# A change to a kernel

A Trainium2 kernel in raw Bass. Each change is traced through the code before it is run; then its result is given, and at the end why.

## The inputs

The reference program's inputs, by name, type and shape:

~~~text
x: float32 [2, 1024, 256]
cond_1024: float32 [2, 256]
L0_cond_weight: float32 [256, 256]
L0_ffn_w_gate: float32 [704, 256]
L0_ffn_w_up: float32 [704, 256]
L0_ffn_w_down: float32 [256, 704]
L1_cond_Wk: float32 [256, 768]
L1_cond_Wr: float32 [256, 768]
L1_ffn_router_w: float32 [32, 256]
L1_ffn_router_b: float32 [32]
L1_ffn_weights1: float32 [32, 256, 64]
L1_ffn_bias1: float32 [32, 64]
L1_ffn_weights2: float32 [32, 64, 256]
L1_ffn_bias2: float32 [32, 256]
~~~

## The kernel

This version passes the check below.

~~~python
from contextlib import ExitStack
import concourse.bass as bass
from concourse import mybir
ALU = mybir.AluOpType
ACT = mybir.ActivationFunctionType
AX = mybir.AxisListType
F32 = mybir.dt.float32
F16 = mybir.dt.float16
BF16 = mybir.dt.bfloat16
I32 = mybir.dt.int32
P = 128
QB = 16
W_SCALE = 32.0
H_SCALE = 16.0
GATE_SCALE = W_SCALE * H_SCALE
def build(nc, x, xt, condt, w_mod, w_gu, w_down, wk, wr, router, router_b, w1, b1, w2, b2, out):
    CH, _, KD, _ = xt.shape
    B = condt.shape[2]
    D = KD * P
    STEPS = P // B
    GU = w_gu.shape[1]
    FF = GU * 64
    KF = (FF + P - 1) // P
    FR = FF - (KF - 1) * P
    G3 = wk.shape[2]
    E = router.shape[2]
    HID = w1.shape[2]
    NB = HID // P
    GRP = 4
    WQ = GU * D + KD * FF
    with ExitStack() as ctx:
        def sb(name, shape, dt=F32):
            return ctx.enter_context(nc.sbuf_tensor(name, shape, dt))
        def bank(name):
            return ctx.enter_context(nc.psum_tensor(name, [P, 512], F32))
        def sem(name):
            return ctx.enter_context(nc.semaphore(name))
        gates = ctx.enter_context(nc.psum_tensor("gates", [P, 3, 512], F32))
        gate_f, gate_o, gate_g = gates[:, 0], gates[:, 1], gates[:, 2]
        turn_a, turn_b = bank("turn_a"), bank("turn_b")
        mm_a, mm_b, mm_c = bank("mm_a"), bank("mm_b"), bank("mm_c")
        wq_in = sb("wq_in", [P, WQ])
        wq_v = sb("wq_v", [P, WQ])
        wq_t = sb("wq_t", [P, WQ])
        wq_c = sb("wq_c", [P, WQ])
        wgu_t = sb("wgu_t", [P, KD, GU * P])
        wdown_t = sb("wdown_t", [P, KF, D])
        wmod = sb("wmod", [P, KD, D])
        wmod2 = sb("wmod2", [P, KD, D])
        wk_s = sb("wk_s", [P, KD, G3])
        wr_s = sb("wr_s", [P, KD, G3])
        wr_hi = sb("wr_hi", [P, KD, G3], F16)
        wr_lo = sb("wr_lo", [P, KD, G3], F16)
        router_s = sb("router_s", [P, KD, E])
        rb_s = sb("rb_s", [1, E])
        w1_s = sb("w1_s", [P, KD, HID])
        b1_s = sb("b1_s", [P, NB])
        w2_s = sb("w2_s", [P, NB, D])
        b2_s = sb("b2_s", [E, D])
        ident = sb("ident", [P, P])
        ones = sb("ones", [P, P])
        zeros = sb("zeros", [P, 512], F16)
        spread = sb("spread", [E, HID], BF16)
        spread_a = sb("spread_a", [E, HID], BF16)
        iota_m = sb("iota_m", [P, E])
        cond_s = sb("cond_s", [P, KD, B])
        ys = sb("ys", [P, KD, B])
        ys2 = sb("ys2", [P, KD, B])
        ys2_b = sb("ys2_b", [P, KD, B, STEPS])
        dvar = sb("dvar", [P, D])
        dsq = sb("dsq", [P, D])
        dinv = sb("dinv", [P, D])
        dtmp = sb("dtmp", [P, D])
        demod = sb("demod", [P, D])
        x_s = sb("x_s", [P, D])
        xt_s = sb("xt_s", [P, KD, P])
        xm = sb("xm", [P, KD, P])
        o_s = sb("o_s", [P, D])
        oq = sb("oq", [P, D])
        oq_t = sb("oq_t", [P, KD, P])
        sig = sb("sig", [P, FF])
        gs = sb("gs", [P, FF])
        hh = sb("hh", [P, FF])
        hq = sb("hq", [P, FF])
        hq_t = sb("hq_t", [P, KF, P])
        q_amax = sb("q_amax", [P, WQ // QB])
        q_inv = sb("q_inv", [P, WQ // QB])
        q_scale = sb("q_scale", [P, WQ // QB])
        q_v = sb("q_v", [P, FF])
        q_c = sb("q_c", [P, FF])
        q_t = sb("q_t", [P, FF])
        x1 = sb("x1", [P, D])
        x1_t = sb("x1_t", [P, KD, P])
        x1_prev = sb("x1_prev", [P, D])
        xp = sb("xp", [P, 3, STEPS * KD * B])
        h16 = sb("h16", [P, 2, 2, KD, B], F16)
        fold0 = sb("fold0", [P, 2, 4 * KD * B + 4])
        fold1 = sb("fold1", [P, 4 * KD * B + 4])
        so = sb("so", [P, KD * B])
        tc = sb("tc", [P, KD * B])
        hist = sb("hist", [P, STEPS, KD, B])
        ht = sb("ht", [P, KD, P])
        top = sb("top", [P, 1])
        cand = sb("cand", [P, E])
        first = sb("first", [P, 1])
        onehot = sb("onehot", [P, E])
        oh_t = sb("oh_t", [E, P])
        oh_tb = sb("oh_tb", [E, P], BF16)
        hid = sb("hid", [P, 2, GRP, P])
        hidm = sb("hidm", [P, 2, GRP, P])
        y_s = sb("y_s", [P, D])
        in_wq, in_mod, in_rec, in_moe = sem("in_wq"), sem("in_mod"), sem("in_rec"), sem("in_moe")
        in_x = sem("in_x")
        consts = sem("consts")
        setup_v = sem("setup_v")
        setup_pe = sem("setup_pe")
        setup_act = sem("setup_act")
        wq_turned, wq_kept = sem("wq_turned"), sem("wq_kept")
        chain, moe_chain = sem("chain"), sem("moe_chain")
        xm_ready, mod_done = sem("xm_ready"), sem("mod_done")
        oq_ready, oq_turned, oqt_ready = sem("oq_ready"), sem("oq_turned"), sem("oqt_ready")
        gu_done, sig_ready = sem("gu_done"), sem("sig_ready")
        hq_ready, hq_turned, hqt_ready = sem("hq_ready"), sem("hq_turned"), sem("hqt_ready")
        down_done, x1_ready, x1_turned, x1t_ready = (sem("down_done"), sem("x1_ready"),
                                                    sem("x1_turned"), sem("x1t_ready"))
        xp_done, xp_ready, seeded = sem("xp_done"), sem("xp_ready"), sem("seeded")
        g_done, f_done, o_done = sem("g_done"), sem("f_done"), sem("o_done")
        f_ready, o_ready, tc_ready = sem("f_ready"), sem("o_ready"), sem("tc_ready")
        c_ready, hi_ready, h_ready, lo_ready = sem("c_ready"), sem("hi_ready"), sem("h_ready"), sem("lo_ready")
        ht_ready, logits_done, top_ready = sem("ht_ready"), sem("logits_done"), sem("top_ready")
        oh_turned, oht_ready = sem("oh_turned"), sem("oht_ready")
        hid_done, hid_ready, hidm_ready = sem("hid_done"), sem("hid_ready"), sem("hidm_ready")
        y_done, y_ready, y_free = sem("y_done"), sem("y_ready"), sem("y_free")
        block = ctx.enter_context(nc.Block())
        CHAIN = 35
        C0 = 22
        MOE_CHAIN = 3
        SEED = 4
        NQ = NB // GRP
        gu_tiles = [(n, min(4, GU - n)) for n in range(0, GU, 4)]
        gu_banks = (mm_a, mm_b, mm_c)
        hid_banks = ((mm_b, mm_c), (mm_b, mm_c), (mm_a, turn_a), (mm_b, mm_c))
        @block.sync
        def _(sp):
            sp.dma_start(wq_in[:, :GU * D], w_gu.rearrange("p j d -> p (j d)")).then_inc(in_wq, 16)
            sp.dma_start(wq_in[:, GU * D:], w_down.rearrange("p j d -> p (j d)")).then_inc(in_wq, 16)
            sp.dma_start(x_s[:], x[0]).then_inc(in_x, 16)
            sp.dma_start(xt_s[:], xt[0]).then_inc(in_x, 16)
            sp.wait_ge(x1_ready, 1)
            sp.dma_start(x_s[:], x[1]).then_inc(in_x, 16)
            sp.dma_start(xt_s[:], xt[1]).then_inc(in_x, 16)
            with sp.Fori(0, CH) as c:
                sp.wait_ge(y_ready, c + 1)
                before = sp.snap((c + (CH - 1)) % CH)
                sp.dma_start(out[bass.ds(before, 1)].rearrange("a p d -> (a p) d"), y_s[:]).then_inc(y_free, 16)
                sp.wait_ge(x1_ready, c + 2)
                after = sp.snap((c + 2) % CH)
                sp.dma_start(x_s[:], x[bass.ds(after, 1)].rearrange("a p d -> (a p) d")).then_inc(in_x, 16)
                sp.dma_start(xt_s[:], xt[bass.ds(after, 1)].rearrange("a p k t -> (a p) k t")).then_inc(in_x, 16)
            sp.wait_ge(y_ready, CH + 1)
            sp.dma_start(out[CH - 1], y_s[:]).then_inc(y_free, 16)
            sp.wait_ge(in_x, 32 * (CH + 2))
            sp.wait_ge(y_free, 16 * (CH + 2))
        @block.gpsimd
        def _(pool):
            pool.dma_start(cond_s[:], condt).then_inc(in_mod, 16)
            pool.dma_start(wmod[:], w_mod).then_inc(in_mod, 16)
            pool.dma_start(wr_s[:], wr).then_inc(in_rec, 16)
            pool.dma_start(wk_s[:], wk).then_inc(in_rec, 16)
            pool.dma_start(router_s[:], router).then_inc(in_moe, 16)
            pool.dma_start(rb_s[:], router_b).then_inc(in_moe, 16)
            pool.dma_start(w1_s[:], w1).then_inc(in_moe, 16)
            pool.dma_start(b1_s[:], b1).then_inc(in_moe, 16)
            pool.dma_start(w2_s[:], w2).then_inc(in_moe, 16)
            pool.dma_start(b2_s[:], b2).then_inc(in_moe, 16)
            pool.memset(ones[:], 1.0).then_inc(consts, 1)
            pool.memset(spread_a[:], 1.0).then_inc(consts, 1)
            pool.iota(iota_m[:], pattern=[[1, E]], base=-E, channel_multiplier=0,
                      allow_small_or_imprecise_dtypes=True).then_inc(consts, 1)
            pool.wait_ge(consts, 3)
            pool.affine_select(out=ident[:], in_=ones[:], pattern=[[1, P]], compare_op=ALU.is_equal,
                               fill=0.0, base=0, channel_multiplier=-1).then_inc(consts, 1)
            pool.affine_select(out=spread[:], in_=spread_a[:], pattern=[[1, HID]], compare_op=ALU.is_ge,
                               fill=0.0, base=0, channel_multiplier=-(HID // E)).then_inc(consts, 1)
            pool.wait_ge(consts, 5)
            pool.affine_select(out=spread_a[:], in_=spread[:], pattern=[[-1, HID]], compare_op=ALU.is_ge,
                               fill=0.0, base=HID // E - 1, channel_multiplier=HID // E).then_inc(consts, 1)
        @block.tensor
        def _(pe):
            pe.wait_ge(consts, 6)
            pe.wait_ge(setup_v, 1)
            for b_ in (gate_g, gate_f, gate_o):
                pe.matmul(b_[:], zeros[:, :P], zeros[:], start=True, stop=True).then_inc(setup_pe, 1)
            pe.wait_ge(setup_v, 4)
            for k in range(KD):
                mm = pe.matmul(turn_b[:, :D], ys2_b[:, k].rearrange("p b t -> p (b t)"), wmod2[:, k],
                               start=(k == 0), stop=(k == KD - 1))
            mm.then_inc(setup_pe, 1)
            pe.wait_ge(setup_v, 5)
            n = 0
            for j in range(GU):
                tb = (turn_a, mm_a)[n % 2]
                if n >= 2:
                    pe.wait_ge(wq_kept, n - 1)
                for k in range(KD):
                    mm = pe.transpose(tb[:, k * P:(k + 1) * P], wq_c[:, j * D + k * P:j * D + (k + 1) * P], ident[:])
                mm.then_inc(wq_turned, 1)
                n += 1
            for f in range(KF):
                tb = (turn_a, mm_a)[n % 2]
                rows = P if f < KF - 1 else FR
                pe.wait_ge(wq_kept, n - 1)
                for k in range(KD):
                    off = GU * D + k * FF + f * P
                    mm = pe.transpose(tb[:rows, k * P:(k + 1) * P], wq_c[:, off:off + rows], ident[:])
                mm.then_inc(wq_turned, 1)
                n += 1
            pe.wait_ge(wq_kept, n)
            pe.wait_ge(in_rec, 32)
            pe.wait_ge(in_moe, 96)
            def modulated(n):
                pe.wait_ge(xm_ready, n + 1)
                for k in range(KD):
                    mm = pe.matmul(mm_a[:, :D], xm[:, k], wmod[:, k], start=(k == 0), stop=(k == KD - 1))
                mm.then_inc(mod_done, 1)
            def turn_oq(n):
                pe.wait_ge(oq_ready, n + 1)
                for k in range(KD):
                    mm = pe.transpose(turn_a[:, k * P:(k + 1) * P], oq[:, k * P:(k + 1) * P], ident[:])
                mm.then_inc(oq_turned, 1)
            def gate_up(n, i, k):
                if i == 0 and k == 0:
                    pe.wait_ge(oqt_ready, n + 1)
                (n0, w), bk = gu_tiles[i], gu_banks[i]
                mm = pe.matmul(bk[:, :w * P], oq_t[:, k], wgu_t[:, k, n0 * P:(n0 + w) * P],
                               start=(k == 0), stop=(k == KD - 1))
                if k == KD - 1:
                    mm.then_inc(gu_done, 1)
            def turn_hq(n):
                pe.wait_ge(hq_ready, n + 1)
                for f in range(KF):
                    rows = P if f < KF - 1 else FR
                    tb = (turn_a, mm_b)[f // 4]
                    mm = pe.transpose(tb[:rows, (f % 4) * P:(f % 4 + 1) * P], hq[:, f * P:f * P + rows], ident[:])
                mm.then_inc(hq_turned, 1)
            def down(n, part):
                if part == 0:
                    pe.wait_ge(hqt_ready, n + 1)
                for f in range(2 * part, 2 * part + 2):
                    rows = P if f < KF - 1 else FR
                    mm = pe.matmul(mm_a[:, :D], hq_t[:rows, f], wdown_t[:rows, f], start=(f == 0), stop=(f == KF - 1))
                if part == KF // 2 - 1:
                    mm.then_inc(down_done, 1)
            def turn_x1(n):
                pe.wait_ge(x1_ready, n + 1)
                for k in range(KD):
                    mm = pe.transpose(turn_a[:, k * P:(k + 1) * P], x1[:, k * P:(k + 1) * P], ident[:])
                mm.then_inc(x1_turned, 1)
            def x_product(n, g):
                if g == 0:
                    pe.wait_ge(x1t_ready, n + 1)
                bk = (mm_a[:, :D], mm_a[:, D:], mm_b[:, :D])[g]
                for m in range(KD):
                    for k in range(KD):
                        mm = pe.matmul(bk[:, m * P:(m + 1) * P], wk_s[:, k, g * D + m * P:g * D + (m + 1) * P],
                                       x1_t[:, k], start=(k == 0), stop=(k == KD - 1))
                if g >= 1:
                    mm.then_inc(xp_done, 1)
            def recurrent(c, s):
                col = s * KD * B
                st = c * STEPS + s
                def part(bk, g, w, piece):
                    for m in range(KD):
                        for k in range(KD):
                            mm = pe.matmul(bk[:, col + m * B:col + (m + 1) * B],
                                           w[:, k, g * D + m * P:g * D + (m + 1) * P],
                                           h16[:, s % 2, piece, k], start=False, stop=True, skip_group_check=True)
                    return mm
                if s % SEED == 0:
                    pe.wait_ge(seeded, c * (STEPS // SEED) + s // SEED + 1)
                pe.wait_ge(hi_ready, st + 1)
                part(gate_g, 2, wr_hi, 0)
                part(gate_g, 2, wr_lo, 0)
                part(gate_f, 0, wr_hi, 0)
                part(gate_f, 0, wr_lo, 0)
                pe.wait_ge(lo_ready, st + 1)
                part(gate_g, 2, wr_hi, 1).then_inc(g_done, 1)
                part(gate_f, 0, wr_hi, 1).then_inc(f_done, 1)
                part(gate_o, 1, wr_hi, 0)
                part(gate_o, 1, wr_lo, 0)
                part(gate_o, 1, wr_hi, 1).then_inc(o_done, 1)
            def route(m):
                pe.wait_ge(ht_ready, m + 1)
                for k in range(KD):
                    pe.matmul(turn_a[:, :E], ht[:, k], router_s[:, k], start=(k == 0), stop=False)
                pe.matmul(turn_a[:, :E], ones[:1, :], rb_s[:], start=False, stop=True).then_inc(logits_done, 1)
            def turn_onehot(m):
                pe.wait_ge(top_ready, m + 1)
                pe.transpose(turn_a[:E, :P], onehot[:], ident[:]).then_inc(oh_turned, 1)
            def out_bias(m):
                pe.wait_ge(oht_ready, m + 1)
                pe.matmul(turn_b[:, :D], oh_t[:], b2_s[:], start=True, stop=False, skip_group_check=True)
            def first(m, q, part):
                hb, mb = hid_banks[q]
                blocks = (range(2), range(2, 3), range(3, 4))[part]
                if part == 0:
                    for j in range(GRP):
                        b0 = (q * GRP + j) * P
                        pe.matmul(mb[:, j * P:(j + 1) * P], spread_a[:, b0:b0 + P], oh_tb[:], start=True, stop=True)
                for j in blocks:
                    b0 = (q * GRP + j) * P
                    for k in range(KD):
                        mm = pe.matmul(hb[:, j * P:(j + 1) * P], w1_s[:, k, b0:b0 + P], ht[:, k],
                                       start=(k == 0), stop=(k == KD - 1))
                if part == 2:
                    mm.then_inc(hid_done, 1)
            def second(m, q, part):
                if part == 0:
                    pe.wait_ge(hidm_ready, m * NQ + q + 1)
                for j in range(2 * part, 2 * part + 2):
                    b0 = q * GRP + j
                    mm = pe.matmul(turn_b[:, :D], hidm[:, q % 2, j], w2_s[:, b0], start=False, stop=(b0 == NB - 1),
                                   skip_group_check=True)
                if q == NQ - 1 and part == 1:
                    mm.then_inc(y_done, 1)
            def background(c, s):
                n = c + 1
                if s == 2:
                    route(c)
                elif s == 3:
                    modulated(n)
                elif s == 6:
                    turn_onehot(c)
                elif s == 8:
                    out_bias(c)
                elif s in (9, 10, 11):
                    first(c, 0, s - 9)
                elif s == 14:
                    turn_oq(n)
                elif 16 <= s < 22:
                    if s == 16:
                        pe.wait_ge(hidm_ready, c * NQ + 1)
                    gate_up(n, (s - 16) // 2, s % 2)
                elif s in (22, 23):
                    second(c, 0, s - 22)
                elif s in (25, 26, 27):
                    if s == 25:
                        pe.wait_ge(chain, C0 + n * CHAIN + 21)
                    first(c, 1, s - 25)
                elif s in (28, 29, 30):
                    first(c, 2, s - 28)
                elif s in (31, 32):
                    second(c, 1, s - 31)
                elif s in (33, 34, 35):
                    first(c, 3, s - 33)
                elif s in (36, 37):
                    second(c, 2, s - 36)
                elif s in (41, 42):
                    second(c, 3, s - 41)
                elif s == 43:
                    turn_hq(n)
                elif s in (46, 47, 48):
                    down(n, s - 46)
                elif s == 50:
                    turn_x1(n)
                elif s in (53, 54, 55):
                    x_product(n, s - 53)
            modulated(0)
            turn_oq(0)
            for i in range(len(gu_tiles)):
                for k in range(KD):
                    gate_up(0, i, k)
            turn_hq(0)
            for part in range(KF // 2):
                down(0, part)
            turn_x1(0)
            for g in range(3):
                x_product(0, g)
            with pe.Fori(0, CH) as c:
                for s in range(STEPS):
                    recurrent(c, s)
                    background(c, s)
            route(CH)
            turn_onehot(CH)
            out_bias(CH)
            for q in range(NQ):
                if q in (1, 3):
                    pe.wait_ge(hidm_ready, CH * NQ + (q + 1) // 2)
                for part in range(3):
                    first(CH, q, part)
                if q >= 1:
                    second(CH, q - 1, 0)
                    second(CH, q - 1, 1)
            second(CH, NQ - 1, 0)
            second(CH, NQ - 1, 1)
        @block.scalar
        def _(act):
            act.wait_ge(setup_v, 5)
            act.activation(dsq[:], dvar[:], ACT.Sqrt).then_inc(setup_act, 1)
            n = 0
            for j in range(GU):
                tb = (turn_a, mm_a)[n % 2]
                act.wait_ge(wq_turned, n + 1)
                act.activation(wgu_t[:, :, j * P:(j + 1) * P], tb[:, :D].rearrange("p (k r) -> p k r", k=KD),
                               ACT.Copy).then_inc(wq_kept, 1)
                n += 1
            for f in range(KF):
                tb = (turn_a, mm_a)[n % 2]
                rows = P if f < KF - 1 else FR
                act.wait_ge(wq_turned, n + 1)
                act.activation(wdown_t[:rows, f], tb[:rows, :D], ACT.Copy).then_inc(wq_kept, 1)
                n += 1
            def keep_oq(n):
                act.wait_ge(oq_turned, n + 1)
                act.activation(oq_t[:].rearrange("p k t -> p (k t)"), turn_a[:, :D], ACT.Copy).then_inc(oqt_ready, 1)
            def sigmoid(n, i):
                (n0, w), bk = gu_tiles[i], gu_banks[i]
                act.wait_ge(gu_done, 3 * n + i + 1)
                act.activation(sig[:, n0 * 64:(n0 + w) * 64].rearrange("p (j r) -> p j r", r=64),
                               bk[:, :w * P].rearrange("p (j r) -> p j r", r=P)[:, :, :64],
                               ACT.Sigmoid).then_inc(sig_ready, 1)
            def keep_hq(n, part):
                if part == 0:
                    act.wait_ge(hq_turned, n + 1)
                    act.activation(hq_t[:, :4].rearrange("p f t -> p (f t)"), turn_a[:], ACT.Copy)
                else:
                    act.activation(hq_t[:, 4], mm_b[:, :P], ACT.Copy)
                    act.activation(hq_t[:FR, 5], mm_b[:FR, P:2 * P], ACT.Copy).then_inc(hqt_ready, 1)
            def keep_x1(n):
                act.wait_ge(x1_turned, n + 1)
                act.activation(x1_t[:].rearrange("p k t -> p (k t)"), turn_a[:, :D], ACT.Copy).then_inc(x1t_ready, 1)
            def keep_xp(n, g):
                act.wait_ge(xp_done, 2 * n + max(g, 1))
                src = (mm_a[:, :D], mm_a[:, D:], mm_b[:, :D])[g]
                act.activation(xp[:, g].rearrange("p (t m b) -> p m b t", t=STEPS, m=KD),
                               src.rearrange("p (m b t) -> p m b t", m=KD, b=B), ACT.Copy,
                               scale=GATE_SCALE).then_inc(xp_ready, 1)
            def gate_functions(c, s):
                col, w = s * KD * B, KD * B
                st = c * STEPS + s
                act.wait_ge(g_done, st + 1)
                act.activation(fold0[:, s % 2, 4:4 + 4 * w].rearrange("p (a b) -> p a b", b=4)[:, :, 0:2],
                               gate_g[:, col:col + w].unsqueeze(2).to_broadcast([P, w, 2]),
                               ACT.Tanh, scale=1.0 / GATE_SCALE)
                act.wait_ge(f_done, st + 1)
                act.activation(fold1[:, 4:4 + 4 * w:4], gate_f[:, col:col + w], ACT.Sigmoid,
                               scale=1.0 / GATE_SCALE).then_inc(f_ready, 1)
                act.wait_ge(o_done, st + 1)
                act.activation(so[:], gate_o[:, col:col + w], ACT.Sigmoid, scale=1.0 / GATE_SCALE).then_inc(o_ready, 1)
                act.wait_ge(c_ready, st + 1)
                act.activation(tc[:], fold0[:, (s + 1) % 2, 3:3 + 4 * w:4], ACT.Tanh).then_inc(tc_ready, 1)
            def keep_onehot(m):
                act.wait_ge(oh_turned, m + 1)
                act.activation(oh_tb[:], turn_a[:E, :P], ACT.Copy)
                act.activation(oh_t[:], turn_a[:E, :P], ACT.Copy).then_inc(oht_ready, 1)
            def hidden(m, q, part):
                hb = hid_banks[q][0]
                if part == 0:
                    act.wait_ge(hid_done, m * NQ + q + 1)
                for j in range(2 * part, 2 * part + 2):
                    b0 = q * GRP + j
                    a = act.activation(hid[:, q % 2, j], hb[:, j * P:(j + 1) * P], ACT.Relu, bias=b1_s[:, b0:b0 + 1])
                if part == 1:
                    a.then_inc(hid_ready, 1)
            def background(c, s):
                n = c + 1
                if s == 7:
                    keep_onehot(c)
                elif s in (12, 13):
                    hidden(c, 0, s - 12)
                elif s == 15:
                    keep_oq(n)
                elif s in (18, 20, 22):
                    sigmoid(n, (s - 18) // 2)
                elif s in (28, 29):
                    hidden(c, 1, s - 28)
                elif s in (31, 32):
                    hidden(c, 2, s - 31)
                elif s in (36, 37):
                    hidden(c, 3, s - 36)
                elif s in (44, 45):
                    keep_hq(n, s - 44)
                elif s == 51:
                    keep_x1(n)
                elif s in (57, 58, 59):
                    keep_xp(n, s - 57)
            keep_oq(0)
            for i in range(len(gu_tiles)):
                sigmoid(0, i)
            keep_hq(0, 0)
            keep_hq(0, 1)
            keep_x1(0)
            for g in range(3):
                keep_xp(0, g)
            with act.Fori(0, CH) as c:
                for s in range(STEPS):
                    gate_functions(c, s)
                    background(c, s)
            keep_onehot(CH)
            for q in range(NQ):
                hidden(CH, q, 0)
                hidden(CH, q, 1)
        @block.vector
        def _(v):
            def quantise(k, src, dst, mag, half, whole, nb, base):
                w = nb * QB
                def blocks(t):
                    return t[:, :w].rearrange("p (n q) -> p n q", q=QB)
                def spread_out(t):
                    return t[:, :nb].unsqueeze(2).to_broadcast([P, nb, QB])
                v.wait_ge(chain, base + (k - 1 if 6 <= k <= 11 else k))
                if k == 0:
                    v.tensor_reduce(q_amax[:, :nb], blocks(src), AX.X, ALU.max, apply_absolute_value=True).then_inc(chain, 1)
                elif k == 1:
                    v.tensor_scalar(q_scale[:, :nb], q_amax[:, :nb], 1.0 / 6.0, 1e-12, ALU.mult, ALU.max).then_inc(chain, 1)
                elif k == 2:
                    v.reciprocal(q_inv[:, :nb], q_scale[:, :nb]).then_inc(chain, 1)
                elif k == 3:
                    v.tensor_tensor(blocks(src), blocks(src), spread_out(q_inv), ALU.mult).then_inc(chain, 1)
                elif k == 4:
                    v.tensor_scalar(mag[:, :w].bitcast(I32), src[:, :w].bitcast(I32), 2 ** 31 - 1, None,
                                    ALU.bitwise_and).then_inc(chain, 1)
                elif k == 5:
                    v.tensor_scalar(half[:, :w], mag[:, :w], 0.25, None, ALU.is_gt).then_inc(chain, 1)
                elif k == 6:
                    v.tensor_scalar(whole[:, :w], mag[:, :w], 5.0, 2.0, ALU.is_gt, ALU.mult).then_inc(chain, 1)
                elif k <= 11:
                    acc = half if k % 2 == 1 else whole
                    mid = (0.75, 3.5, 1.25, 2.5, 1.75)[k - 7]
                    v.scalar_tensor_tensor(acc[:, :w], mag[:, :w], mid, acc[:, :w], ALU.is_gt, ALU.add).then_inc(chain, 1)
                elif k == 12:
                    v.scalar_tensor_tensor(mag[:, :w], whole[:, :w], 2.0, half[:, :w], ALU.mult, ALU.add).then_inc(chain, 1)
                elif k == 13:
                    v.scalar_tensor_tensor(mag[:, :w].bitcast(I32), src[:, :w].bitcast(I32), -2 ** 31,
                                           mag[:, :w].bitcast(I32), ALU.bitwise_and, ALU.bitwise_or).then_inc(chain, 1)
                else:
                    return v.scalar_tensor_tensor(blocks(dst), blocks(mag), 0.5, spread_out(q_scale), ALU.mult, ALU.mult)
            v.memset(zeros[:], 0.0).then_inc(setup_v, 1)
            v.memset(fold0[:], 0.0)
            v.memset(y_s[:], 0.0).then_inc(y_free, 16)
            v.memset(hist[:], 0.0)
            v.memset(ht[:], 0.0)
            v.memset(x1_prev[:], 0.0)
            v.memset(fold1[:], 1.0).then_inc(chain, 1)
            v.wait_ge(chain, 1)
            v.memset(fold1[:, 2::4], 0.0)
            v.wait_ge(in_mod, 32)
            v.tensor_scalar(ys[:], cond_s[:], D ** -0.5, None, ALU.mult).then_inc(setup_v, 1)
            v.wait_ge(setup_v, 2)
            v.tensor_tensor(ys2[:], ys[:], ys[:], ALU.mult).then_inc(setup_v, 1)
            v.tensor_tensor(wmod2[:], wmod[:], wmod[:], ALU.mult)
            v.wait_ge(setup_v, 3)
            v.tensor_copy(ys2_b[:], ys2[:].unsqueeze(3).to_broadcast([P, KD, B, STEPS])).then_inc(setup_v, 1)
            v.tensor_copy(fold0[:, 0, 3:3 + 4 * KD * B:4], cond_s[:].rearrange("p k b -> p (k b)"))
            v.tensor_scalar(h16[:, 0, 0], cond_s[:], H_SCALE, None, ALU.mult).then_inc(hi_ready, 1)
            v.wait_ge(hi_ready, 1)
            v.scalar_tensor_tensor(h16[:, 0, 1], cond_s[:], H_SCALE, h16[:, 0, 0], ALU.mult,
                                   ALU.subtract).then_inc(lo_ready, 1)
            v.wait_ge(in_rec, 32)
            v.tensor_scalar(wr_hi[:], wr_s[:], W_SCALE, None, ALU.mult).then_inc(chain, 1)
            v.wait_ge(chain, 2)
            v.scalar_tensor_tensor(wr_lo[:], wr_s[:], W_SCALE, wr_hi[:], ALU.mult, ALU.subtract)
            v.wait_ge(in_wq, 32)
            for k in range(14):
                quantise(k, wq_in, wq_c, wq_v, wq_c, wq_t, WQ // QB, 2)
            quantise(14, wq_in, wq_c, wq_v, wq_c, wq_t, WQ // QB, 2).then_inc(chain, 1)
            v.wait_ge(setup_pe, 4)
            v.tensor_scalar(dvar[:], turn_b[:, :D], 1e-8, None, ALU.add).then_inc(setup_v, 1)
            v.wait_ge(setup_act, 1)
            v.reciprocal(dinv[:], dsq[:]).then_inc(chain, 1)
            v.wait_ge(chain, 18)
            v.tensor_tensor(dtmp[:], dinv[:], dinv[:], ALU.mult).then_inc(chain, 1)
            v.wait_ge(chain, 19)
            v.tensor_tensor(dtmp[:], dtmp[:], dvar[:], ALU.mult).then_inc(chain, 1)
            v.wait_ge(chain, 20)
            v.tensor_scalar(dtmp[:], dtmp[:], -0.5, 1.5, ALU.mult, ALU.add).then_inc(chain, 1)
            v.wait_ge(chain, 21)
            v.tensor_tensor(demod[:], dinv[:], dtmp[:], ALU.mult).then_inc(chain, 1)
            def modulate(n):
                v.wait_ge(in_x, 32 * (n + 1))
                v.tensor_tensor(xm[:].rearrange("p k (b t) -> p (k b) t", b=B),
                                xt_s[:].rearrange("p k (b t) -> p (k b) t", b=B),
                                ys[:].rearrange("p k b -> p (k b)").unsqueeze(2).to_broadcast([P, KD * B, STEPS]),
                                ALU.mult).then_inc(xm_ready, 1)
            def demodulate(n):
                v.wait_ge(mod_done, n + 1)
                v.tensor_tensor(o_s[:], mm_a[:, :D], demod[:], ALU.mult).then_inc(chain, 1)
            def quantise_o(n, k):
                last = quantise(k, o_s, oq, q_v, q_c, q_t, D // QB, C0 + n * CHAIN + 1)
                if k == 14:
                    last.then_inc(oq_ready, 1)
            def swiglu(n, i):
                k0 = C0 + n * CHAIN + 15
                (n0, w), bk = gu_tiles[i], gu_banks[i]
                f = slice(n0 * 64, (n0 + w) * 64)
                both = bk[:, :w * P].rearrange("p (j r) -> p j r", r=P)
                v.wait_ge(sig_ready, 3 * n + i + 1)
                v.tensor_tensor(gs[:, f].rearrange("p (j r) -> p j r", r=64), both[:, :, :64],
                                sig[:, f].rearrange("p (j r) -> p j r", r=64), ALU.mult).then_inc(chain, 1)
                v.wait_ge(chain, k0 + 2 * i + 1)
                v.tensor_tensor(hh[:, f].rearrange("p (j r) -> p j r", r=64), both[:, :, 64:],
                                gs[:, f].rearrange("p (j r) -> p j r", r=64), ALU.mult).then_inc(chain, 1)
            def quantise_h(n, k):
                last = quantise(k, hh, hq, q_v, q_c, q_t, FF // QB, C0 + n * CHAIN + 21)
                if k == 14:
                    last.then_inc(hq_ready, 1)
            def residual(n):
                v.wait_ge(down_done, n + 1)
                v.tensor_tensor(x1[:], mm_a[:, :D], x_s[:], ALU.add).then_inc(x1_ready, 1)
            def seed(s):
                w = KD * B
                v.tensor_copy(gates[:, :, s * w:(s + SEED) * w], xp[:, :, s * w:(s + SEED) * w]).then_inc(seeded, 1)
            def cell(c, s):
                w = KD * B
                st = c * STEPS + s
                v.wait_ge(f_ready, st + 1)
                v.tensor_tensor_scan(fold0[:, (s + 1) % 2, 0:4 * w], fold0[:, s % 2, 2:2 + 4 * w],
                                     fold1[:, 2:2 + 4 * w], 0.0, ALU.subtract, ALU.mult).then_inc(c_ready, 1)
                if s % SEED == 0:
                    v.wait_ge(o_ready, st + 1)
                    if s + SEED == STEPS:
                        v.wait_ge(xp_ready, 3 * (c + 2))
                    seed((s + SEED) % STEPS)
                v.wait_ge(tc_ready, st + 1)
                nxt = h16[:, (s + 1) % 2]
                v.scalar_tensor_tensor(nxt[:, 0].rearrange("p k b -> p (k b)"), so[:], H_SCALE, tc[:],
                                       ALU.mult, ALU.mult).then_inc(hi_ready, 1)
                v.scalar_tensor_tensor(hist[:, s].rearrange("p k b -> p (k b)"), so[:], H_SCALE, tc[:],
                                       ALU.mult, ALU.mult).then_inc(h_ready, 1)
                v.wait_ge(h_ready, st + 1)
                v.tensor_tensor(nxt[:, 1], hist[:, s], nxt[:, 0], ALU.subtract).then_inc(lo_ready, 1)
            def states(t0, t1):
                op = None
                for k in range(KD):
                    op = v.tensor_scalar(ht[:, k].rearrange("p (b t) -> p b t", b=B)[:, :, t0:t1],
                                         hist[:, t0:t1, k].rearrange("p t b -> p b t"), 1.0 / H_SCALE, None, ALU.mult)
                return op
            def route(m, k):
                k0 = m * MOE_CHAIN
                if k == 0:
                    v.wait_ge(logits_done, m + 1)
                    v.tensor_reduce(top[:], turn_a[:, :E], AX.X, ALU.max).then_inc(moe_chain, 1)
                    v.wait_ge(moe_chain, k0 + 1)
                    v.scalar_tensor_tensor(cand[:], turn_a[:, :E], top[:, 0:1], iota_m[:], ALU.is_equal,
                                           ALU.mult).then_inc(moe_chain, 1)
                else:
                    v.wait_ge(moe_chain, k0 + 2)
                    v.tensor_reduce(first[:], cand[:], AX.X, ALU.min).then_inc(moe_chain, 1)
                    v.wait_ge(moe_chain, k0 + 3)
                    v.tensor_scalar(onehot[:], iota_m[:], first[:, 0:1], None, ALU.is_equal).then_inc(top_ready, 1)
            def mask(m, q):
                v.wait_ge(hid_ready, m * NQ + q + 1)
                v.tensor_tensor(hidm[:, q % 2].rearrange("p j t -> p (j t)"), hid_banks[q][1][:],
                                hid[:, q % 2].rearrange("p j t -> p (j t)"), ALU.mult).then_inc(hidm_ready, 1)
            def finish(m):
                v.wait_ge(y_done, m + 1)
                v.wait_ge(y_free, 16 * (m + 1))
                v.scalar_tensor_tensor(y_s[:], turn_b[:, :D], 0.0, x1_prev[:], ALU.max, ALU.add).then_inc(y_ready, 1)
            def background(c, s):
                n = c + 1
                if s == 0:
                    states(3 * STEPS // 4, STEPS).then_inc(ht_ready, 1)
                elif s == 1:
                    modulate(n)
                elif s in (3, 4):
                    route(c, s - 3)
                elif s == 5:
                    demodulate(n)
                elif 6 <= s < 13:
                    for k in ((0, 1), (2, 3), (4, 5, 6), (7, 8), (9, 10), (11, 12), (13, 14))[s - 6]:
                        quantise_o(n, k)
                elif s == 14:
                    mask(c, 0)
                elif s in (19, 21, 23):
                    swiglu(n, (s - 19) // 2)
                elif s in (30, 33, 38):
                    mask(c, {30: 1, 33: 2, 38: 3}[s])
                elif 24 <= s < 41:
                    slots = [t for t in range(24, 41) if t not in (30, 33, 38)]
                    for k in ((0,), (1, 2), (3,), (4,), (5, 6), (7,), (8,), (9,), (10,), (11,), (12,), (13,), (14,), ())[slots.index(s)]:
                        quantise_h(n, k)
                elif s == 44:
                    finish(c)
                elif s == 46:
                    v.tensor_copy(x1_prev[:], x1[:])
                elif s == 48:
                    states(0, 3 * STEPS // 4)
                elif s == 49:
                    residual(n)
            modulate(0)
            demodulate(0)
            for k in range(15):
                quantise_o(0, k)
            for i in range(len(gu_tiles)):
                swiglu(0, i)
            for k in range(15):
                quantise_h(0, k)
            residual(0)
            v.wait_ge(xp_ready, 3)
            seed(0)
            with v.Fori(0, CH) as c:
                for s in range(STEPS):
                    cell(c, s)
                    background(c, s)
            states(3 * STEPS // 4, STEPS).then_inc(ht_ready, 1)
            route(CH, 0)
            route(CH, 1)
            for q in range(NQ):
                mask(CH, q)
            finish(CH)
def kernel(**inputs):
    import numpy as np
    import concourse.bacc as bacc
    from concourse.bass_utils import run_bass_kernel_spmd
    a = {k: np.ascontiguousarray(v) for k, v in inputs.items()}
    x = a["x"]
    B, S, D = x.shape
    CH, T = S * B // P, P // B
    KD = D // P
    xc = x.reshape(B, CH, T, D).transpose(1, 0, 2, 3).reshape(CH, P, D)
    FF = a["L0_ffn_w_gate"].shape[0]
    gu = np.concatenate([a["L0_ffn_w_gate"].reshape(FF // 64, 64, D), a["L0_ffn_w_up"].reshape(FF // 64, 64, D)], axis=1)
    E, _, H = a["L1_ffn_weights1"].shape
    def halves(w):
        return w.reshape(KD, P, -1).transpose(1, 0, 2)
    laid = {
        "x": xc,
        "xt": xc.transpose(0, 2, 1).reshape(CH, KD, P, P).transpose(0, 2, 1, 3),
        "condt": halves(a["cond_1024"].T),
        "w_mod": halves(a["L0_cond_weight"]),
        "w_gu": gu.transpose(1, 0, 2),
        "w_down": halves(a["L0_ffn_w_down"]),
        "wk": halves(a["L1_cond_Wk"]),
        "wr": halves(a["L1_cond_Wr"]),
        "router": halves(a["L1_ffn_router_w"].T),
        "router_b": a["L1_ffn_router_b"].reshape(1, E),
        "w1": halves(a["L1_ffn_weights1"].transpose(1, 0, 2).reshape(D, E * H)),
        "b1": a["L1_ffn_bias1"].reshape(E * H // P, P).T,
        "w2": a["L1_ffn_weights2"].reshape(E * H // P, P, D).transpose(1, 0, 2),
        "b2": a["L1_ffn_bias2"],
    }
    laid = {k: np.ascontiguousarray(v) for k, v in laid.items()}
    nc = bacc.Bacc("TRN2", target_bir_lowering=False, num_devices=1)
    args = [nc.dram_tensor(f"in_{k}", v.shape, mybir.dt.from_np(v.dtype), kind="ExternalInput").ap() for k, v in laid.items()]
    args.append(nc.dram_tensor("out", (CH, P, D), F32, kind="ExternalOutput").ap())
    build(nc, *args)
    r = run_bass_kernel_spmd(nc, [{f"in_{k}": v for k, v in laid.items()}], core_ids=[0])
    got = r.results[0]["out"]
    return got.reshape(CH, B, T, D).transpose(1, 0, 2, 3).reshape(B, S, D)
~~~

## The check

Each version is built for the chip and then run in the instruction-level simulator with its race detector on. The run must end, and the outputs must be finite and agree with the reference within bounds. A version can fail by a data race, a semaphore race, a deadlock, NaN or inf, wrong values, a read of memory that it has not written, or a refusal by the build. The simulator fills memory that was never written with NaN and refuses most reads of bytes that still belong to an earlier tile. The race detector takes semaphore waits and drains, with what follows from them, as order. Queue order serves between TensorE's matmuls and transposes, except in the row-tile case below; on another engine it does not order a compute instruction's write after an earlier compute instruction's read, whatever the distance. It also counts as data races, when nothing orders them, two engines on one PSUM bank and 32-partition quadrant, reads included; two matmuls from different row tiles of one tiling mode into one bank and quadrant; and two Pool instructions in which different Q7 cores both read or both write the same 16 partitions, the cores being counted from each operand's start partition. A wait on an engine's compute instruction covers its earlier compute instructions. Most reads of SBUF or PSUM bytes last written under another tensor's name are refused, padding included.

## Change 1, to the kernel above

~~~diff
--- before.py
+++ after.py
@@ -7,6 +7,7 @@
 F32 = mybir.dt.float32
 F16 = mybir.dt.float16
 BF16 = mybir.dt.bfloat16
+F32R = mybir.dt.float32r
 I32 = mybir.dt.int32
 P = 128
 QB = 16
@@ -48,6 +49,8 @@
         wmod = sb("wmod", [P, KD, D])
         wmod2 = sb("wmod2", [P, KD, D])
         wk_s = sb("wk_s", [P, KD, G3])
+        wk_r = sb("wk_r", [P, KD, G3], F32R); junk = 0
+        xy = sb("xy", [P, D], F32R)
         wr_s = sb("wr_s", [P, KD, G3])
         wr_hi = sb("wr_hi", [P, KD, G3], F16)
         wr_lo = sb("wr_lo", [P, KD, G3], F16)
@@ -90,7 +93,7 @@
         q_c = sb("q_c", [P, FF])
         q_t = sb("q_t", [P, FF])
         x1 = sb("x1", [P, D])
-        x1_t = sb("x1_t", [P, KD, P])
+        x1_t = sb("x1_t", [P, KD, P], F32R)
         x1_prev = sb("x1_prev", [P, D])
         xp = sb("xp", [P, 3, STEPS * KD * B])
         h16 = sb("h16", [P, 2, 2, KD, B], F16)
@@ -112,6 +115,8 @@
         in_wq, in_mod, in_rec, in_moe = sem("in_wq"), sem("in_mod"), sem("in_rec"), sem("in_moe")
         in_x = sem("in_x")
         consts = sem("consts")
+        probe = sem("probe")
+        probe2 = sem("probe2")
         setup_v = sem("setup_v")
         setup_pe = sem("setup_pe")
         setup_act = sem("setup_act")
@@ -146,6 +151,16 @@
             sp.dma_start(wq_in[:, GU * D:], w_down.rearrange("p j d -> p (j d)")).then_inc(in_wq, 16)
             sp.dma_start(x_s[:], x[0]).then_inc(in_x, 16)
             sp.dma_start(xt_s[:], xt[0]).then_inc(in_x, 16)
+            sp.dma_start(cond_s[:], condt).then_inc(in_mod, 16)
+            sp.dma_start(wmod[:], w_mod).then_inc(in_mod, 16)
+            sp.dma_start(wr_s[:], wr).then_inc(in_rec, 16)
+            sp.dma_start(wk_s[:], wk).then_inc(in_rec, 16)
+            sp.dma_start(router_s[:], router).then_inc(in_moe, 16)
+            sp.dma_start(rb_s[:], router_b).then_inc(in_moe, 16)
+            sp.dma_start(w1_s[:], w1).then_inc(in_moe, 16)
+            sp.dma_start(b1_s[:], b1).then_inc(in_moe, 16)
+            sp.dma_start(w2_s[:], w2).then_inc(in_moe, 16)
+            sp.dma_start(b2_s[:], b2).then_inc(in_moe, 16)
             sp.wait_ge(x1_ready, 1)
             sp.dma_start(x_s[:], x[1]).then_inc(in_x, 16)
             sp.dma_start(xt_s[:], xt[1]).then_inc(in_x, 16)
@@ -163,21 +178,14 @@
             sp.wait_ge(y_free, 16 * (CH + 2))
         @block.gpsimd
         def _(pool):
-            pool.dma_start(cond_s[:], condt).then_inc(in_mod, 16)
-            pool.dma_start(wmod[:], w_mod).then_inc(in_mod, 16)
-            pool.dma_start(wr_s[:], wr).then_inc(in_rec, 16)
-            pool.dma_start(wk_s[:], wk).then_inc(in_rec, 16)
-            pool.dma_start(router_s[:], router).then_inc(in_moe, 16)
-            pool.dma_start(rb_s[:], router_b).then_inc(in_moe, 16)
-            pool.dma_start(w1_s[:], w1).then_inc(in_moe, 16)
-            pool.dma_start(b1_s[:], b1).then_inc(in_moe, 16)
-            pool.dma_start(w2_s[:], w2).then_inc(in_moe, 16)
-            pool.dma_start(b2_s[:], b2).then_inc(in_moe, 16)
             pool.memset(ones[:], 1.0).then_inc(consts, 1)
             pool.memset(spread_a[:], 1.0).then_inc(consts, 1)
             pool.iota(iota_m[:], pattern=[[1, E]], base=-E, channel_multiplier=0,
                       allow_small_or_imprecise_dtypes=True).then_inc(consts, 1)
             pool.wait_ge(consts, 3)
+            pool.wait_ge(in_rec, 32)
+            pool.wait_ge(chain, 2)
+            pool.tensor_tensor(xy[:], wr_s[:,0,:D], wk_r[:,0,:D].bitcast(F32), ALU.subtract).then_inc(probe,1)
             pool.affine_select(out=ident[:], in_=ones[:], pattern=[[1, P]], compare_op=ALU.is_equal,
                                fill=0.0, base=0, channel_multiplier=-1).then_inc(consts, 1)
             pool.affine_select(out=spread[:], in_=spread_a[:], pattern=[[1, HID]], compare_op=ALU.is_ge,
@@ -217,6 +225,7 @@
                 n += 1
             pe.wait_ge(wq_kept, n)
             pe.wait_ge(in_rec, 32)
+            pe.wait_ge(probe, 1)
             pe.wait_ge(in_moe, 96)
             def modulated(n):
                 pe.wait_ge(xm_ready, n + 1)
@@ -262,7 +271,7 @@
                 bk = (mm_a[:, :D], mm_a[:, D:], mm_b[:, :D])[g]
                 for m in range(KD):
                     for k in range(KD):
-                        mm = pe.matmul(bk[:, m * P:(m + 1) * P], wk_s[:, k, g * D + m * P:g * D + (m + 1) * P],
+                        mm = pe.matmul(bk[:, m * P:(m + 1) * P], wk_r[:, k, g * D + m * P:g * D + (m + 1) * P],
                                        x1_t[:, k], start=(k == 0), stop=(k == KD - 1))
                 if g >= 1:
                     mm.then_inc(xp_done, 1)
@@ -557,8 +566,9 @@
             v.scalar_tensor_tensor(h16[:, 0, 1], cond_s[:], H_SCALE, h16[:, 0, 0], ALU.mult,
                                    ALU.subtract).then_inc(lo_ready, 1)
             v.wait_ge(in_rec, 32)
-            v.tensor_scalar(wr_hi[:], wr_s[:], W_SCALE, None, ALU.mult).then_inc(chain, 1)
-            v.wait_ge(chain, 2)
+            v.tensor_copy(wk_r[:], wk_s[:]).then_inc(chain,1)
+            v.tensor_scalar(wr_hi[:], wr_s[:], W_SCALE, None, ALU.mult).then_inc(probe2, 1)
+            v.wait_ge(probe2, 1)
             v.scalar_tensor_tensor(wr_lo[:], wr_s[:], W_SCALE, wr_hi[:], ALU.mult, ALU.subtract)
             v.wait_ge(in_wq, 32)
             for k in range(14):
@@ -740,7 +750,7 @@
         "b2": a["L1_ffn_bias2"],
     }
     laid = {k: np.ascontiguousarray(v) for k, v in laid.items()}
-    nc = bacc.Bacc("TRN2", target_bir_lowering=False, num_devices=1)
+    nc = bacc.Bacc("TRN2", target_bir_lowering=False, num_devices=1, dynamic_dma_scratch_size=1024)
     args = [nc.dram_tensor(f"in_{k}", v.shape, mybir.dt.from_np(v.dtype), kind="ExternalInput").ap() for k, v in laid.items()]
     args.append(nc.dram_tensor("out", (CH, P, D), F32, kind="ExternalOutput").ap())
     build(nc, *args)
~~~

### Trace

1. The diff, hunk by hunk.
 - A name `F32R` is added.
 - `wk_r` [P, KD, G3] in F32R, `xy` [P, D] in F32R and an unused `junk` are added.
 - `x1_t` changes from F32 to F32R.
 - Semaphores `probe` and `probe2` are added.
 - Ten input DMAs move from the gpsimd queue to the sync queue, with the same targets and semaphores.
 - Pool loses those DMAs. It gains waits on `in_rec` 32 and `chain` 2, and a `tensor_tensor` into `xy` that increments `probe`.
 - TensorE gains `pe.wait_ge(probe, 1)`.
 - `x_product` reads `wk_r` instead of `wk_s`.
 - VectorE copies `wk_s` to `wk_r` with the `chain` increment. `wr_hi` now increments `probe2`, and `wr_lo` waits on it.
 - `dynamic_dma_scratch_size=1024` is passed to Bacc.

2. Shapes. `mm_a[:, :D]` and `mm_a[:, D:]` each take D columns of 512, so D = 256 and KD = 2. The slots run to s = 59, which fits STEPS = 64 and B = 2. The six `f` blocks with a partial last one and three `gu_tiles` fit GU = 11, FF = 704 and FR = 64. `wk` has G3 = 768. The four `hid_banks` give NB = 16 and HID = 2048.

3. Space. The four `wq_*` buffers of 4224 floats take 67584 bytes. `w1_s` and `w2_s` take 32768, and the whole old list, with E = 32, comes to about 209160 bytes per partition. The Trainium skill's SBUF page gives 224 KiB active less a 16 KiB descriptor scratch, which is 212992 bytes. `wk_r` adds 2·768·4 = 6144 and `xy` adds 1024, giving about 216328. That exceeds the old limit, but the scratch argument is cut to 1024. If that sets the carveout in bytes, about 228352 bytes are left. The margin is then about 12 KB, so the sum fits.

4. Does the smaller scratch starve a software-generated DMA? Every DMA in the gpsimd block is removed, and the remaining DMAs are all `sp.dma_start`. The skill's DMA page places the descriptor rings on the GpSimd path only. No transfer casts: the DMA destinations `cond_s`, `wmod`, `wr_s`, `wk_s` and the rest keep F32. Closed.

5. Do the moved DMAs wait on something that waits on them? They are issued before `sp.wait_ge(x1_ready, 1)`, with no wait ahead of them. `in_mod` reaches 32, `in_rec` 32 and `in_moe` 96, since two, two and six transfers at 16 are present. Each consumer waits for the full total (32, 32, 96), so interleaved partial increments cannot satisfy a wait early.

6. `chain` by hand. `fold1`'s memset gives 1. The next increment is now `v.tensor_copy(wk_r[:], wk_s[:]).then_inc(chain,1)`, which gives 2. Then `quantise(0…)` waits for base 2 + 0 and makes it 3, and k = 14 makes it 17. `dinv` makes 18 and the code waits for 18. The last setup operation makes 22 = C0. One increment replaced one increment, so no later count moves. Every increment comes from VectorE.

7. Are `wr_hi` to `wr_lo` and their readers ordered? `wr_hi` increments `probe2` to 1 and `v.wait_ge(probe2, 1)` stands before `wr_lo`, which reads it. TensorE reads both in `recurrent` after waits such as `hi_ready` and `seeded`. `seeded` follows on VectorE long after these writes, and a wait covers the earlier instructions of that engine. Ordered.

8. The Pool instruction. It reads `wr_s[:,0,:D]`, landed by `in_rec` 32. It reads `wk_r[:,0,:D].bitcast(F32)`, written by VectorE under that name and covered by `chain` 2. The element size stays 4, so the bitcast keeps the shape [128, 256]. All operands are in SBUF and start at partition 0, so each core serves its own 16 partitions. `xy` has no reader and no second writer.

9. Deadlock? TensorE waits for `consts` 6, which now sits behind Pool's wait on `chain` 2. VectorE reaches `chain` 2 through `in_mod`, `setup_v` 2 and 3, `hi_ready` 1 and `in_rec` 32. All of those are its own increments or DMAs. It first needs TensorE at `setup_pe` 4, later. There is no cycle.

10. `wk_r` into TensorE. `pe.wait_ge(probe, 1)` follows Pool's instruction, which itself waited for `chain` 2, so the copy precedes every `x_product`. `x1_t` is written by `keep_x1` and guarded by `x1t_ready` n + 1. The next write follows `x1_turned`, which TensorE signals after the previous product. No new race. Both operands of the matmul are F32R and the output is an F32 bank. Both were produced by instructions with an F32R output, not by a bare reinterpretation. The moving width is 128, and two `k` passes use `start` then `stop`.

11. What happens to the values? The copies into `wk_r` and `x1_t` convert to float32r. The DMA page says a float32r destination always counts as a cast, so a full-width fp32 product is not assured. The Trainium skill does not say how many mantissa bits survive. The product feeds `xp`, scaled by `GATE_SCALE`, and seeds every gate of all 64 steps.

12. Sensitivity of that path. The unchanged kernel carries the recurrent weights and state as high and low fp16 parts with three products, which is near fp32 accuracy. The state then enters `route`, where `top` is a maximum and `ALU.is_equal` chooses one expert. A shift of order 1e-4 in a logit changes nothing for most tokens, yet a token whose two best logits nearly tie takes another expert entirely. Its output row is then finite but far off. The errors also pass through `cell` from step to step. The FP4 rounding in `quantise` lies before this product and is untouched.

13. Weighing. Order, counts, space and deadlock all close, the riskiest new access being TensorE's read of `wk_r`, closed by `pe.wait_ge(probe, 1)`. What is left is reduced precision on the gate inputs, which is possible rather than certain to break the bounds. It depends on the rounding of float32r and on near ties in the routing. The forecast leans slightly towards finite values that miss the reference. A pass is nearly as likely.

Verdict before the run: it gives wrong values (chance of passing: 46 in 100).

### Result

The version passed the check.

## Why change 1 passed

A near version failed with a semaphore race:

~~~text
SemaphoreRace: DVE (I-3886) waits for semaphore $106 probe >= 1, which can be met by DVE (I-3884) (incremented it to 1) and also by Pool (I-111) (incremented it to 2): on hardware the wait may pass after either.
~~~

From that version to this one:

~~~diff
--- before.py
+++ after.py
@@ -117,4 +117,5 @@
         consts = sem("consts")
         probe = sem("probe")
+        probe2 = sem("probe2")
         setup_v = sem("setup_v")
         setup_pe = sem("setup_pe")
@@ -225,5 +226,5 @@
             pe.wait_ge(wq_kept, n)
             pe.wait_ge(in_rec, 32)
-            pe.wait_ge(probe, 2)
+            pe.wait_ge(probe, 1)
             pe.wait_ge(in_moe, 96)
             def modulated(n):
@@ -567,6 +568,6 @@
             v.wait_ge(in_rec, 32)
             v.tensor_copy(wk_r[:], wk_s[:]).then_inc(chain,1)
-            v.tensor_scalar(wr_hi[:], wr_s[:], W_SCALE, None, ALU.mult).then_inc(probe, 1)
-            v.wait_ge(probe, 1)
+            v.tensor_scalar(wr_hi[:], wr_s[:], W_SCALE, None, ALU.mult).then_inc(probe2, 1)
+            v.wait_ge(probe2, 1)
             v.scalar_tensor_tensor(wr_lo[:], wr_s[:], W_SCALE, wr_hi[:], ALU.mult, ALU.subtract)
             v.wait_ge(in_wq, 32)
~~~

The easiest place to break was the pair of new semaphores. VectorE's `wr_lo` reads `wr_hi`, so its wait must mean that `wr_hi` has been written. In this version only VectorE's `wr_hi` instruction increments `probe2`, so `v.wait_ge(probe2, 1)` has one possible source. Only Pool's `tensor_tensor` into `xy` increments `probe`, and TensorE waits with `pe.wait_ge(probe, 1)`.

The near version used `probe` for both. The message says that DVE (I-3886) waiting for `probe >= 1` could be met by DVE (I-3884), incrementing it to 1, or by Pool (I-111), incrementing it to 2. These are the `wr_hi` instruction and Pool's subtract, the only two that increment `probe` there. The last wait before Pool's subtract is for `chain` 2, which the `wk_r` copy supplies just before `wr_hi`. Its increment can therefore land while `wr_hi` is unfinished, and `wr_lo` could then read `wr_hi` before it is written. The rule, from the check and the message, is that two unordered increments must not each be able to meet one wait.

The moved `chain` increment stays sound: the copy replaces the `wr_hi` increment, so `chain` still reaches 2 there and 22 at `C0`. The F32R product met the bounds in the simulator; on the chip it is not run.

The trace in hindsight. Step 12 went wrong. Step 11 is true that the product is "scaled by `GATE_SCALE`", and `gate_functions` applies `scale=1.0 / GATE_SCALE`, so the scale does not enlarge a relative error. Step 12 assumed a logit shift "of order 1e-4" and a near tie in `route`, with no rounding width, bound or data behind either. The high and low fp16 parts of the recurrent product show nothing about the tolerance on the input product. The printed code left only unknowns there, which supports no lean towards wrong values in step 13.

Step 7 closes the `probe2` wait without saying that nothing else increments it; that exclusion is the point the near version missed. Step 13 credits `pe.wait_ge(probe, 1)` alone. The chain from VectorE's `residual` through `x1_turned` to `x1t_ready` also orders the `wk_r` copy before `x_product`.

To carry over. When a change adds a wait and an increment, list every instruction that increments that semaphore and check that each increment the wait does not count is ordered after the wait or after the increments it counts. A precision change with no printed rounding width or bound gives no ground for forecasting wrong values.
